# A change to a kernel

A Trainium2 kernel in raw Bass. Each change is traced through the code before it is run; then its result is given, and at the end why.

## The inputs

From the reference program:

~~~python
kernel_name = 'mk_gnn_resnorm_d2_gnn_r8_8e4340'
~~~

The reference program's inputs, by name, type and shape:

~~~text
x: float32 [6250, 256]
src: int32 [106250]
dst: int32 [106250]
edge_attr_256: float32 [106250, 256]
L0_gnn_W1: float32 [256, 256]
L0_gnn_b1: float32 [256]
L0_gnn_W2: float32 [256, 256]
L0_gnn_b2: float32 [256]
L0_gnn_bn1_gamma: float32 [256]
L0_gnn_bn1_beta: float32 [256]
L0_gnn_bn1_mean: float32 [256]
L0_gnn_bn1_var: float32 [256]
L0_gnn_bn2_gamma: float32 [256]
L0_gnn_bn2_beta: float32 [256]
L0_gnn_bn2_mean: float32 [256]
L0_gnn_bn2_var: float32 [256]
L1_gnn_W1m: float32 [256, 256]
L1_gnn_b1m: float32 [256]
L1_gnn_W2m: float32 [256, 256]
L1_gnn_b2m: float32 [256]
L1_gnn_W1u: float32 [256, 512]
L1_gnn_b1u: float32 [512]
L1_gnn_W2u: float32 [512, 256]
L1_gnn_b2u: float32 [256]
L1_gnn_gamma: float32 [256]
L1_gnn_beta: float32 [256]
~~~

## The kernel

This version passes the check below. Parts that the changes do not touch are left out, as marked.

~~~python
from contextlib import ExitStack
import numpy as np
import concourse.bass as bass
from concourse import mybir
ALU = mybir.AluOpType
ACT = mybir.ActivationFunctionType
AX_X = mybir.AxisListType.X
F32 = mybir.dt.float32
F32R = mybir.dt.float32r
I32 = mybir.dt.int32
P = 128
D = 256
KD = D // P
TILES = 8
PAIRS = TILES // 2
# ... lines 16 to 19 left out
ROUND = 16
PER_ROUND = ROUND // PAIRS
ERING = 8
AHEAD = 3
# ... lines 24 to 42 left out
def groups(eng, body, first, stop):
    for i in range(first):
        for q in range(PER_ROUND):
            body(i, q)
    with eng.Fori(0, stop - first) as r:
        for q in range(PER_ROUND):
            body(r + first, q)
def known(n):
    return isinstance(n, int)
def build(nc, x, xT, src, dst, edge, edgeT, w1T, w2T, w1m, w2mT, w1u, w2u, vt, vr, out):
# ... lines 53 to 55 left out
    G = -(-E // GROUP)
    T = G * TILES
    M = G * PAIRS
# ... lines 59 to 65 left out
    assert M == ROUND * C and G > full and KH == 2 * KD and G <= 512 and CHUNK % 2 == 0 and N % 2 == 0
    chunks = [(c * CHUNK, min(CHUNK, N - c * CHUNK)) for c in range(C)]
    need = [min(G, PER_ROUND * (c + 1) + 1) for c in range(C)]
# ... lines 69 to 81 left out
    def groups_needed(c):
        return need[c] if known(c) else PER_ROUND * c + PER_ROUND + 1
# ... lines 84 to 88 left out
    z_dram = nc.dram_tensor("z_scratch", [G, P, AHEAD * D], F32, kind="Internal").ap()
    with ExitStack() as ctx:
        def sb(name, shape, dt=F32):
            return ctx.enter_context(nc.sbuf_tensor(name, shape, dt))
        def sem(name):
            return ctx.enter_context(nc.semaphore(name))
        def sems(name, n):
            return [sem(f"{name}{i}") for i in range(n)]
        bank = [ctx.enter_context(nc.psum_tensor(f"bank{i}", [P, 512], F32)) for i in range(8)]
        acc = sb("acc", [P, KD + 1, NPAD])
        e_all = sb("e_all", [P, ERING, 2 * D])
        e_sb = [e_all[:, s, :].rearrange("p (t d) -> p t d", d=D) for s in range(ERING)]
        eT_sb = [e_all[:, s, 0:KD * (2 * P if s % PAIRS < 2 else P)].rearrange("p (k e) -> p k e", k=KD)
                 for s in range(ERING)]
        m_all = sb("m_all", [P, ROUND, 2, D + 4])
        m_sb = [m_all[:, s, :, 0:D] for s in range(ROUND)]
        with ExitStack() as first:
            def sb_first(name, shape):
                return first.enter_context(nc.sbuf_tensor(name, shape, F32))
            ez_sb = [sb_first(f"ez{s}", [P, KD, AHEAD * P]) for s in range(2)]
            zc_sb = [sb_first(f"zc{s}", [P, AHEAD * D]) for s in range(2)]
# ... lines 110 to 150 left out
        flat = node[:].rearrange("p i n -> p (i n)")
        dst_i = flat[:, 0:T].rearrange("p (g u) -> p g u", u=TILES).bitcast(I32)
        TB = -(-T // P)
        ends_f = [flat[:, (1 + i) * TB * P:(2 + i) * TB * P] for i in range(2)]
        ends_i = [e.bitcast(I32) for e in ends_f]
        w2mT_sb = node[:, 6, :].rearrange("p (k m) -> p k m", k=KD)
        w1u_sb = node[:, 7:9, :]
        b2u_row = node[0:1, 9, 0:D].rearrange("a (k p) -> a k p", k=KD)
        win_f, late = node[0:1, 10, 0:G], node[0:1, 10, 128:128 + G]
        assert 3 * TB * P <= 6 * 2 * D and G <= 128
        def vec(name, k):
            return vt_sb[:, VT.index(name), k:k + 1]
        def row(name, rows):
            i = len(VR) if name == "b2u" else VR.index(name)
            return vr_sb[0:rows, i, :].unsqueeze(1).broadcast_to([rows, BLK, D])
        dst_in, vt_in, consts_in, ends_in, lists_in = map(sem, ("dst_in", "vt_in", "consts_in", "ends_in", "lists_in"))
        src_first, src_rest = sem("src_first"), sem("src_rest")
        consts_made = sem("consts_made")
        tiny = sem("tiny")
        win_ready, win_spread, extent_ready, counted, general_made = map(
            sem, ("win_ready", "win_spread", "extent_ready", "counted", "general_made"))
        lists_float, lists_turned, lists_made, rows_spread = map(
            sem, ("lists_float", "lists_turned", "lists_made", "rows_spread"))
# ... lines 174 to 180 stand in the diff
        waited = sem("waited")
        gen_go, gen_added, gen_rel, gen_sel, gen_seg, gen_copied, gen_turned, gen_acc = map(
            sem, ("gen_go", "gen_added", "gen_rel", "gen_sel", "gen_seg", "gen_copied", "gen_turned", "gen_acc"))
        (xt_in, a_h, a_xc, a_f, a_z1, a_g, a_z2, a_t, a_u, a_uT, a_rs, a_x1, a_x1T, a_x1Ts, a_xab, a_y, a_yr, a_clear,
         a_dev, xab_out, y_out) = map(sem, (
            "xt_in", "a_h", "a_xc", "a_f", "a_z1", "a_g", "a_z2", "a_t", "a_u", "a_uT", "a_rs", "a_x1", "a_x1T",
            "a_x1Ts", "a_xab", "a_y", "a_yr", "a_clear", "a_dev", "xab_out", "y_out"))
        (xa_in, xb_in, b_q, b_v0, b_v, b_g0, b_g, b_w, b_r, b_s, b_nb, b_o, b_dev, o_out) = map(sem, (
            "xa_in", "xb_in", "b_q", "b_v0", "b_v", "b_g0", "b_g", "b_w", "b_r", "b_s", "b_nb", "b_o", "b_dev", "o_out"))
        block = ctx.enter_context(nc.Block())
        def first_edge(g):
            return E - GROUP if g >= full else g * GROUP
        def edge_rows(n):
            g, j = divmod(n, PAIRS)
            rows = edge[first_edge(g):first_edge(g) + GROUP, :].rearrange("(p u) d -> p u d", u=TILES)
            return rows[:, 2 * j:2 * j + 2, :]
        def edge_columns(g, first, last):
            e0 = first_edge(g)
            return edgeT[:, e0 + first * P:e0 + last * P].rearrange("(k p) e -> p k e", p=P)
        def ends(array, first, last):
            return array[first * GROUP:last * GROUP].rearrange("(g p u) -> p g u", p=P, u=TILES)
        def last_ends(array):
            return array[E - GROUP:E].rearrange("(p u) -> p u", u=TILES)
        def nodes_T(array, c):
            n0, w = chunks[c]
            return array.rearrange("(k p) n -> p k n", p=P)[:, :, n0:n0 + w]
        def node_rows(array, c):
            n0, w = chunks[c]
# ... lines 209 to 216 stand in the diff
            return 16 * (2 * i + s // ERING + 1)
        def e_used_again(i, s):
            each = 32 if s % PAIRS == 2 else 16
            return each * (2 * i) + each * (s // ERING + 1) + 16 * (M // ERING)
        def m_used(i):
            return 32 * i + 32
        def m_used_again(i):
            return 32 * i + 32 + 32 * (M // ROUND)
        def ez_used(i, q):
            return 32 * i + 16 * (q // 2 + 1)
        @block.sync
        def _(sp):
            sp.dma_start(src_p[:, 0:2, :], ends(src, 0, 2)).then_inc(src_first, 16)
            sp.dma_start(vt_sb[:], vt).then_inc(vt_in, 16)
            for n in range(ERING):
                sp.dma_start(e_sb[n], edge_rows(n)).then_inc(e_in[n], 16)
            sp.dma_start(w1m_sb[:], w1m.rearrange("(k p) m -> p k m", p=P)).then_inc(consts_in, 16)
            for g in range(2):
                sp.dma_start(ez_sb[g][:], edge_columns(g, TILES - AHEAD, TILES)).then_inc(ez_in[g], 16)
            for tile, array in ((w1T_sb, w1T), (w2T_sb, w2T), (w2mT_sb, w2mT), (w1u_sb, w1u), (w2u_sb, w2u)):
                sp.dma_start(tile[:], array.rearrange("(k p) m -> p k m", p=P)).then_inc(consts_in, 16)
            sp.dma_start(vr_sb[:, 0:len(VR), :], vr.partition_broadcast(P)).then_inc(consts_in, 16)
            sp.dma_start(b2u_row[:], vt[:, VT.index("b2u"):VT.index("b2u") + 1, :].rearrange("p a k -> a k p"),
                         allow_slow_non_contiguous=True).then_inc(consts_in, 16)
            sp.dma_start(src_p[:, 2:full, :], ends(src, 2, full)).then_inc(src_rest, 16)
            sp.dma_start(src_p[:, full, :], last_ends(src)).then_inc(src_rest, 16)
            def load_again(n):
                g, j = divmod(n, PAIRS)
                slot = n % ERING
                if j < 3:
                    sp.dma_start(eT_sb[slot], edge_columns(g, 2 * j, 2 * j + (2 if j < 2 else 1))).then_inc(e_in[slot], 16)
                if j == 2:
                    sp.wait_ge(z_out[g % 2], 16 * (g // 2 + 1))
                    sp.dma_start(e_all[:, slot, D:2 * D], z_dram[g, :, 0:D]).then_inc(e_in[slot], 16)
                if j == 3:
                    sp.dma_start(e_all[:, slot, :], z_dram[g, :, D:3 * D]).then_inc(e_in[slot], 16)
# ... lines 253 to 259 stand in the diff
                    sp.dma_start(ez_sb[(g + 1) % 2][:], edge_columns(g + 1, TILES - AHEAD, TILES)
                                 ).then_inc(ez_in[(g + 1) % 2], 16)
                if j == 3 and 1 <= g <= G:
                    sp.wait_ge(z_kept, g)
                    sp.dma_start(z_dram[g - 1], zc_sb[(g - 1) % 2][:]).then_inc(z_out[(g - 1) % 2], 16)
            def edges_second(n):
                g, j = divmod(n, PAIRS)
                if n + ERING < M:
                    if j < 3:
                        sp.wait_ge(z_made, 3 * g + j + 1)
                    if j >= 2:
                        sp.wait_ge(z_put, 2 * g + j - 1)
                    load_again(n + ERING)
            def node_a(i, s):
                if (c := due(A_AT, -10, i, s)) is not None:
                    if c:
                        sp.wait_ge(a_h, c)
                        sp.wait_ge(a_xc, c)
                    else:
                        sp.wait_ge(lists_made, 2)
                    sp.dma_start(xt_n[:, :, 0:chunks[c][1]], nodes_T(xT, c)).then_inc(xt_in, 16)
                if (c := due(A_AT, 18, i, s)) is not None:
                    rows = chunks[c][1] // 2
                    sp.wait_ge(a_xab, 2 * (c + 1))
                    sp.dma_start(node_rows(xa_dram, c), xa_n[0:rows, :, :]).then_inc(xab_out, 16)
                    sp.dma_start(node_rows(xb_dram, c), xb_n[0:rows, :, :]).then_inc(xab_out, 16)
                if (c := due(A_AT, 22, i, s)) is not None:
                    sp.wait_ge(a_yr, c + 1)
                    sp.dma_start(node_rows(y_dram, c), y_n[0:chunks[c][1] // 2, :, :]).then_inc(y_out, 16)
            def node_b(i, s):
                for offset, done, tile, array, loaded in ((0, b_r, xa_l, xa_dram, xa_in), (8, b_s, xb_l, xb_dram, xb_in)):
                    if (c := due(B_AT, offset, i, s)) is not None:
                        if c:
                            sp.wait_ge(done, c)
                        else:
                            sp.wait_ge(xab_out, 32 * C)
                        sp.dma_start(tile[0:chunks[c][1] // 2, :, :], node_rows(array, c)).then_inc(loaded, 16)
                if (c := due(B_AT, 35, i, s)) is not None:
# ... lines 298 to 304 stand in the diff
            is_general = sp.value_load(general[0:1, 0:1], min_val=0, max_val=1)
            with sp.If(is_general > 0):
                for n in range(PAIRS * (G + 1)):
                    edges_first(n)
                for n in range(A_END + 1):
                    node_a(*divmod(n, ROUND))
                prefill()
                for n in range(M):
                    edges_second(n)
                for n in range(B_END + 1):
                    node_b(*divmod(n, ROUND))
            with sp.Else():
                for n in range(A_END + 1):
                    edges_first(n)
                    node_a(*divmod(n, ROUND))
                prefill()
                for n in range(B_END + 1):
                    edges_second(n)
                    node_b(*divmod(n, ROUND))
            sp.wait_ge(o_out, 16 * C)
        @block.gpsimd
        def _(pool):
            def gather(table, sources, n):
                g, j = divmod(n, PAIRS)
                for t in range(2):
                    pool.indirect_dma_start(
                        out=m_sb[n % ROUND][:, t, :], out_offset=None, in_=table,
# ... lines 332 to 344 left out
            for n in range(2 * PAIRS, M):
# ... lines 346 to 348 left out
            pool.wait_ge(lists_made, 2)
            pool.wait_ge(pair_summed, M)
            pool.wait_ge(y_out, 16 * C)
            for n in range(M):
                if n >= ROUND:
                    pool.wait_ge(added, M + n - ROUND + 1)
                gather(y_dram, src_u, n)
        @block.scalar
        def _(act):
            whole = full * TILES
            blocks, left = divmod(whole, P)
            act.dma_start(win_i[:, 0:full], dst[0:full * GROUP].rearrange("(a g e) -> a g e", a=1, e=GROUP)[:, :, 0],
                          allow_slow_non_contiguous=True).then_inc(dst_in, 16)
            act.dma_start(win_i[:, full:G], dst[E - GROUP:E - GROUP + 1].rearrange("(a b) -> a b", a=1)
                          ).then_inc(dst_in, 16)
            act.dma_start(dst_i[:, full, :], last_ends(dst)).then_inc(dst_in, 16)
            act.dma_start(dst_i[:, 0:full, :], ends(dst, 0, full)).then_inc(dst_in, 16)
            for array, tile in ((src, ends_i[0]), (dst, ends_i[1])):
                act.dma_start(tile[:, 0:blocks * P].rearrange("t (b p) -> t b p", p=P),
                              array[0:blocks * P * P].rearrange("(b t p) -> t b p", t=P, p=P)).then_inc(lists_in, 16)
                act.dma_start(tile[0:left, blocks * P:(blocks + 1) * P],
                              array[blocks * P * P:whole * P].rearrange("(t p) -> t p", p=P)).then_inc(lists_in, 16)
                act.dma_start(tile[left:left + TILES, blocks * P:(blocks + 1) * P],
                              array[E - GROUP:E].rearrange("(t p) -> t p", p=P)).then_inc(lists_in, 16)
            act.wait_ge(acc_zero, 1)
            act.copy(acc[:], zero[:].unsqueeze(2).broadcast_to([P, KD + 1, NPAD])).then_inc(acc_zero, 1)
            act.wait_ge(w_fused, 1)
            for k in range(KD):
                act.copy(wmu_sb[:, k, :], bank[k][:]).then_inc(w_kept, 1)
# ... lines 378 to 383 stand in the diff
                    w = span(c)[1]
                    act.wait_ge(xt_in, 16 * c + 16)
                    if later(c):
                        act.wait_ge(a_u, c)
                    for k in range(KD):
                        last = act.activation(xc_n[:, k, 0:w], xt_n[:, k, 0:w], ACT.Identity, bias=bn_c[:, 1, k:k + 1])
                    last.then_inc(a_xc, 1)
                if (c := due(A_AT, 1, i, s)) is not None:
                    w = span(c)[1]
                    act.wait_ge(a_h, c + 1)
                    if later(c):
                        act.wait_ge(a_z1, c)
                    for k in range(KD):
                        last = act.activation(f_n[:, k, 0:w], h_n[:, k, 0:w], ACT.Identity,
                                              bias=bn_c[:, 0, k:k + 1], scale=bn_s[:, 0, k:k + 1])
                    last.then_inc(a_f, 1)
                if (c := due(A_AT, 4, i, s)) is not None:
                    w = span(c)[1]
                    act.wait_ge(a_z1, c + 1)
                    if later(c):
                        act.wait_ge(a_z2, c)
                    for k in range(KD):
                        last = act.activation(g_n[:, k, 0:w], node_bank(c, 0)[:, k * CHUNK:k * CHUNK + w], ACT.Gelu,
# ... lines 407 to 418 left out
                if (c := due(A_AT, 17, i, s)) is not None:
                    w = span(c)[1]
                    act.wait_ge(a_x1T, c + 1)
                    if later(c):
                        act.wait_ge(a_y, c)
                    act.copy(x1T_n[:, :, 0:w],
                             node_bank(c, 1)[:, 0:KD * CHUNK].rearrange("p (k n) -> p k n", n=CHUNK)[:, :, 0:w]
                             ).then_inc(a_x1Ts, 1)
            def node_b(i, s):
                for half, (offset, made, done) in enumerate(((4, b_v0, b_g0), (8, b_v, b_g))):
                    if (c := due(B_AT, offset, i, s)) is not None:
                        w = span(c)[1]
                        act.wait_ge(made, c + 1)
                        if later(c):
                            act.wait_ge(b_w, c)
                        for k in range(KD):
                            last = act.activation(g2_n[:, half, k, 0:w], bank[3][:, k * CHUNK:k * CHUNK + w],
                                                  ACT.Gelu, bias=vec(("b1u_lo", "b1u_hi")[half], k))
                        last.then_inc(done, 1)
                if (c := due(B_AT, 33, i, s)) is not None:
                    rows = span(c)[1] // 2
                    act.wait_ge(b_nb, c + 1)
                    if later(c):
                        act.wait_ge(o_out, 16 * c)
                    for b in range(BLK):
# ... lines 444 to 459 stand in the diff
                    act.wait_ge(taken, ROUND * i + s - ZBANKS + 1)
                lo = D if s % PAIRS == 2 else 0
                if lo:
                    act.wait_ge(z_made, 3 * (PER_ROUND * i + s // PAIRS) + 3)
                act.copy(z_bank(s)[:, lo:2 * D], e_all[:, s % ERING, lo:2 * D]).then_inc(z_put, 1)
            def gelu(i, s):
                act.wait_ge(added, M + ROUND * i + s + 1)
                if not (known(i) and ROUND * i + s < ZBANKS):
                    act.wait_ge(pair_summed, M + ROUND * i + s - ZBANKS + 1)
                act.activation(m_hi[s % ZBANKS][:], z_bank(s)[:], ACT.Gelu).then_inc(act_high, 1)
                act.activation(z_bank(s)[:], z_bank(s)[:], ACT.Gelu).then_inc(act_made, 1)
            def copy_sums(first, i, q):
                h = PER_ROUND * i + q
                act.wait_ge(pair_summed, first + PAIRS * h + PAIRS)
                if not (known(h) and first == 0 and h < 2):
                    act.wait_ge(sum_turned, first // PAIRS + h - 1)
                act.copy(sum_n[q % 2][:], bank[q % 2][0:WIN, 0:D + 1]).then_inc(sum_copied, 1)
# ... lines 477 to 489 stand in the diff
                if not known(i) or i * ROUND + s < M:
                    if j == 1:
                        put_z(i, s + 1, act_low)
                    gelu(i, s)
                    if j == 1:
                        put_z(i, s + 2, act_low)
                before = (i, q - 2) if q >= 2 else (i - 1, q - 2 + PER_ROUND)
                if j == 0 and (not known(i) or 0 <= PER_ROUND * before[0] + before[1] < G):
                    copy_sums(M, *before)
# ... lines 499 to 506 stand in the diff
                for j in range(PAIRS):
                    s = PAIRS * q + j
                    act.wait_ge(gen_added, ROUND * i + s + 1)
                    act.activation(m_sb[s], m_sb[s], ACT.Gelu).then_inc(act_made, 1)
            with act.If(is_general > 0):
                groups(act, relu_general, 1, C)
                rounds(act, node_a, *LOOP_A, A_END)
# ... lines 514 to 519 stand in the diff
        def _(pe):
            pe.wait_ge(win_ready, 1)
            pe.matmul(bank[7][:, 0:G], ones[0:1, :], win_f[:], start=True, stop=True).then_inc(win_spread, 1)
            pe.wait_ge(extent_ready, 1)
            pe.matmul(bank[6][:, 0:1], ones[:], extent[:, 2:3], start=True, stop=True).then_inc(counted, 1)
            pe.wait_ge(consts_made, 5)
            for i in range(2):
                pe.wait_ge(lists_float, i + 1)
                for b in range(TB):
                    tiles = min(P, T - b * P)
                    last = pe.transpose(bank[2 + 2 * i + b // 4][:, b % 4 * P:b % 4 * P + tiles],
                                        ends_f[i][0:tiles, b * P:(b + 1) * P], ident[0:tiles, 0:tiles])
                last.then_inc(lists_turned, 1)
            pe.wait_ge(consts_in, 16 * 8)
            pe.wait_ge(vt_in, 16)
            pe.wait_ge(general_made, 1)
            for i in range(KD):
                for k in range(KD):
                    pe.matmul(bank[i][:], w2mT_sb[:, k, i * P:(i + 1) * P], w1u_sb[:, k, :],
                              start=(k == 0), stop=(k == KD - 1))
            for k in range(KD):
                last = pe.matmul(bank[6][0:1, :], vec("b2m", k), w1u_sb[:, k, :], start=(k == 0), stop=(k == KD - 1))
            last.then_inc(w_fused, 1)
            pe.wait_ge(lists_made, 2)
            pe.matmul(bank[7][:, 0:D], ones[0:1, :], b2u_row[:].rearrange("a k p -> a (k p)"), start=True, stop=True
                      ).then_inc(rows_spread, 1)
            pe.wait_ge(w_kept, KD + 3)
            is_general = pe.value_load(general[0:1, 0:1], min_val=0, max_val=1)
            def dense(psum, weights, values, w):
                for i in range(KD):
                    for k in range(KD):
                        last = pe.matmul(psum[:, i * CHUNK:i * CHUNK + w], weights[:, k, i * P:(i + 1) * P],
                                         values[:, k, 0:w], start=(k == 0), stop=(k == KD - 1))
                return last
            def node_a(i, s):
# ... lines 555 to 561 stand in the diff
                if (c := due(A_AT, 5, i, s)) is not None:
                    pe.wait_ge(a_g, c + 1)
                    dense(node_bank(c, 0), w2T_sb, g_n, span(c)[1]).then_inc(a_z2, 1)
                if (c := due(A_AT, 9, i, s)) is not None:
                    rows = span(c)[1] // 2
                    pe.wait_ge(a_u, c + 1)
                    if later(c) and not (known(c) and c == C - 1):
                        pe.wait_ge(a_yr, c)
                    for b in range(BLK):
                        for k in range(KD):
                            last = pe.transpose(node_bank(c, 1)[0:rows, b * D + k * P:b * D + (k + 1) * P],
                                                u_n[:, k, b * rows:(b + 1) * rows], ident[:])
                    last.then_inc(a_uT, 1)
                if (c := due(A_AT, 15, i, s)) is not None:
                    rows = span(c)[1] // 2
                    pe.wait_ge(a_x1, c + 1)
                    for b in range(BLK):
                        for k in range(KD):
                            last = pe.transpose(node_bank(c, 1)[:, k * CHUNK + b * rows:k * CHUNK + (b + 1) * rows],
                                                x1_n[0:rows, b, k * P:(k + 1) * P], ident[0:rows, 0:rows])
                    last.then_inc(a_x1T, 1)
                if (c := due(A_AT, 18, i, s)) is not None:
                    rows = span(c)[1] // 2
# ... lines 585 to 590 left out
            def node_b(i, s):
                for half, (offset, made) in enumerate(((3, b_v0), (7, b_v))):
                    if (c := due(B_AT, offset, i, s)) is not None:
# ... lines 594 to 600 left out
                        for f in range(KD):
                            psum = bank[3][:, f * CHUNK:f * CHUNK + w]
# ... lines 603 to 608 left out
                for b in range(BLK):
                    if (c := due(B_AT, 11 + b, i, s)) is not None:
# ... lines 611 to 613 left out
                        for k in range(KH):
                            last = pe.matmul(bank[3][0:rows, b * D:(b + 1) * D],
# ... lines 616 to 620 left out
                for k in range(KD):
                    last = pe.matmul(psum[:, TURN + k * WIN:TURN + (k + 1) * WIN], sums[:, k * P:(k + 1) * P],
                                     ident[0:WIN, 0:WIN], start=True, stop=True, is_transpose=True, skip_group_check=True)
                if degrees:
                    last = pe.matmul(psum[:, TURN + KD * WIN:512], sums[:, D:D + 1].broadcast_to([WIN, P]),
                                     ident[0:WIN, 0:WIN], start=True, stop=True, skip_group_check=True)
                return last
            def tile_sums(psum, selection, slot, u):
                return pe.matmul(psum[:, 0:D + 1], selection[:, u, :].bitcast(F32), m_all[:, slot, u % 2, 0:D + 1],
                                 start=(u == 0), stop=(u == TILES - 1), skip_group_check=True)
            def sum_all_windows(h, q):
                pe.sem_inc(gen_go, 1)
                with pe.Fori(0, NW) as k:
                    n = h * NW + k
                    pe.wait_ge(gen_sel, n + 1)
                    pe.wait_ge(gen_acc, n + 1)
                    for u in range(TILES):
                        last = tile_sums(bank[0], sel[0], PAIRS * q + u // 2, u)
                    last.then_inc(gen_seg, 1)
                    pe.wait_ge(gen_copied, n + 1)
                    turn_sums(bank[0], sum_n[0], True).then_inc(gen_turned, 1)
                pe.wait_ge(gen_seg, (h + 1) * NW)
                pe.sem_inc(pair_summed, PAIRS)
# ... lines 644 to 657 stand in the diff
                pe.wait_ge(act_made, ROUND * i + s + 1)
                if j == 0:
                    pe.wait_ge(sel_made, g + 1)
                    if not (known(g) and g < 2):
                        pe.wait_ge(acc_done, g - 1)
                for u in (2 * j, 2 * j + 1):
                    last = tile_sums(bank[q % 2], sel[q % 2], s, u)
                last.then_inc(pair_summed, 1)
            def turn_group(first, i, q):
                h = first + PER_ROUND * i + q
                pe.wait_ge(sum_copied, h + 1)
                if first:
                    pe.wait_ge(acc_done, h)
                turn_sums(bank[2 if first else q % 2], sum_n[q % 2], first == 0).then_inc(sum_turned, 1)
            def product(i, s, taken):
                pe.wait_ge(e_in[s % ERING], e_used_again(i, s))
                if not (known(i) and ROUND * i + s < ZBANKS):
                    pe.wait_ge(taken, ROUND * i + s - ZBANKS + 1)
                for t in range(2 if s % PAIRS < 2 else 1):
                    for k in range(KD):
                        last = pe.matmul(z_bank(s)[:, t * D:(t + 1) * D], eT_sb[s % ERING][:, k, t * P:(t + 1) * P],
                                         w1m_sb[:, k, :], start=(k == 0), stop=(k == KD - 1))
                last.then_inc(z_made, 1)
            def sums_split(i, s):
                q, j = divmod(s, PAIRS)
                h = G + PER_ROUND * i + q
# ... lines 684 to 690 left out
                for t in range(2):
                    u = 2 * j + t
                    for part in (m_lo, m_hi):
                        last = pe.matmul(bank[q % 2][:, 0:D], sel[q % 2][:, u, :], part[s % ZBANKS][:, t * D:(t + 1) * D],
# ... lines 695 to 697 left out
            def first_pass(i, s):
                q, j = divmod(s, PAIRS)
                if not known(i) or i * ROUND + s < M:
# ... lines 701 to 703 left out
                before = (i, q - 1) if q else (i - 1, PER_ROUND - 1)
                if j == 1 and (not known(i) or 0 <= PER_ROUND * before[0] + before[1] < G):
                    turn_group(0, *before)
                node_a(i, s)
            def second_pass(i, s):
                q, j = divmod(s, PAIRS)
                if j < 3 and (not known(i) or i * ROUND + s < M):
                    product(i, s, act_low)
                earlier = (i, s - 4) if s >= 4 else (i - 1, s - 4 + ROUND)
                if not known(i) or 0 <= ROUND * earlier[0] + earlier[1] < M:
                    sums_split(*earlier)
                before = (i, 0) if q == 3 else (i - 1, q + 1)
                if j == 0 and (not known(i) or 0 <= PER_ROUND * before[0] + before[1] < G):
                    turn_group(G, *before)
                node_b(i, s)
            def sums_general(i, q):
                for a in range(AHEAD):
                    ahead(i, q, a)
                pe.wait_ge(act_made, ROUND * i + PAIRS * (q + 1))
                sum_all_windows(PER_ROUND * i + q, q)
            def products_general(i, q):
                for j in range(3):
                    product(i, PAIRS * q + j, gen_added)
                pe.wait_ge(act_made, M + ROUND * i + PAIRS * (q + 1))
                sum_all_windows(G + PER_ROUND * i + q, q)
            def banks_left():
                pe.wait_ge(a_t, C)
                pe.wait_ge(a_yr, C)
                pe.wait_ge(z_kept, G)
# ... lines 733 to 743 left out
        def _(dve):
# ... lines 745 to 754 left out
            def rsqrt_guess(y, v, t, variance):
                yield dve.tensor_scalar(v, variance, EPS, None, ALU.add)
                yield dve.tensor_scalar(t.bitcast(I32), v.bitcast(I32), 1, None, ALU.logical_shift_right)
                yield dve.tensor_scalar(y.bitcast(I32), t.bitcast(I32), -1.0, RSQRT_GUESS, ALU.mult, ALU.add)
            def newton(y, v, t):
                yield dve.tensor_tensor(t, y, y, ALU.mult)
                yield dve.scalar_tensor_tensor(out=t, in0=t, scalar=-0.5, in1=v, op0=ALU.mult, op1=ALU.mult)
                yield dve.scalar_tensor_tensor(out=y, in0=t, scalar=1.5, in1=y, op0=ALU.add, op1=ALU.mult)
# ... lines 763 to 788 left out
            dve.tensor_tensor(bn_c[:, 1, :], bn_t[:, 1, :], v["bn2_beta"], ALU.add).then_inc(bn_made, 1)
# ... lines 790 to 803 left out
            link(dve.tensor_copy(win_bc[:], bank[7][:, 0:G]))
# ... lines 805 to 814 left out
            dve.tensor_scalar(general[:], bank[6][:, 0:1], 1.0, None, ALU.min).then_inc(general_made, 1)
            if repeated:
                link(dve.tensor_tensor(rel_p[:, G - 1, :], rel_p[:, G - 1, :], repeat_p[:], ALU.add))
# ... lines 818 to 823 left out
            for i, to in enumerate((src_u, rel_u)):
                dve.wait_ge(lists_turned, i + 1)
                flat_to = to[:].rearrange("p g u -> p (g u)")
                dve.tensor_copy(flat_to[:, 0:4 * P], bank[2 + 2 * i][:])
                link(dve.tensor_copy(flat_to[:, 4 * P:T], bank[3 + 2 * i][:, 0:T - 4 * P]))
            link(from_window(rel_u))
            if repeated:
                link(dve.tensor_tensor(rel_u[:, G - 1, :], rel_u[:, G - 1, :], repeat_u[:], ALU.add))
            dve.sem_inc(lists_made, 2)
            dve.wait_ge(w_kept, KD + 1)
            dve.tensor_tensor(bmu_lo[:], bank[6][0:1, :], bmu_hi[:].bitcast(F32), ALU.subtract).then_inc(w_kept, 1)
            dve.wait_ge(rows_spread, 1)
            dve.tensor_copy(vr_sb[:, len(VR), :], bank[7][:, 0:D]).then_inc(w_kept, 1)
# ... lines 837 to 841 left out
            def selection(rel, first, i, q):
                h = first + PER_ROUND * i + q
                if not (known(h) and h < 2):
                    dve.wait_ge(pair_summed, PAIRS * h - PAIRS)
                g = PER_ROUND * i + q
                positions = rel[:, g, :] if known(g) else rel[:, bass.ds(g, 1), :].rearrange("p a u -> p (a u)")
                select(q % 2, positions.unsqueeze(2)).then_inc(sel_made, 1)
            def accumulate(psum, w, rows, done):
                at_w = acc[:, 0:rows, bass.ds(w, WIN)]
                dve.tensor_tensor(at_w, at_w, psum[:, TURN:TURN + rows * WIN].rearrange("p (k n) -> p k n", n=WIN),
                                  ALU.add).then_inc(done, 1)
            def accumulate_group(first, i, q, rows):
                h = first + PER_ROUND * i + q
                g = PER_ROUND * i + q
                w = dve.value_load(win_i[0:1, g:g + 1] if known(g) else win_i[0:1, bass.ds(g, 1)], min_val=0, max_val=N - 1)
                dve.wait_ge(sum_turned, h + 1)
                if not (known(h) and h < 1):
                    dve.wait_ge(acc_done, h)
                accumulate(bank[2 if first else q % 2], w, rows, acc_done)
            def all_windows(rel, first, i, q, rows):
                g = PER_ROUND * i + q
                h = first + g
                if not (known(h) and h < 1):
                    dve.wait_ge(acc_done, h)
                dve.tensor_tensor(rel_k[:], rel[:, bass.ds(g, 1), :].rearrange("p a u -> p (a u)"),
                                  win_bc[:, bass.ds(g, 1)].broadcast_to([P, TILES]), ALU.add).then_inc(gen_rel, 1)
                with dve.Fori(0, NW) as k:
                    n = h * NW + k
                    dve.wait_ge(gen_rel, h * (NW + 1) + k + 1)
                    select(0, rel_k[:].unsqueeze(2)).then_inc(gen_sel, 1)
                    dve.wait_ge(gen_sel, n + 1)
                    dve.tensor_scalar(rel_k[:], rel_k[:], float(-WIN), None, ALU.add).then_inc(gen_rel, 1)
                    dve.wait_ge(gen_seg, n + 1)
                    dve.tensor_copy(sum_n[0][:], bank[0][0:WIN, 0:D + 1]).then_inc(gen_copied, 1)
                    dve.wait_ge(gen_turned, n + 1)
                    accumulate(bank[0], k * WIN, rows, gen_acc)
# ... lines 878 to 886 stand in the diff
                if j < 3:
                    dve.wait_ge(z_made, 3 * g + j + 1)
                if j >= 2:
                    dve.wait_ge(z_put, 2 * g + j - 1)
                dve.wait_ge(m_in[s], m_used_again(i))
                z = z_bank(s)[:].rearrange("p (t d) -> p t d", d=D)
                dve.tensor_tensor(z if in_place else m_sb[s], z, m_sb[s], ALU.add).then_inc(done, 1)
            def low_part(i, s):
                dve.wait_ge(act_high, ROUND * i + s + 1)
                dve.wait_ge(act_made, M + ROUND * i + s + 1)
                dve.tensor_tensor(m_lo[s % ZBANKS][:], z_bank(s)[:], m_hi[s % ZBANKS][:].bitcast(F32), ALU.subtract
                                  ).then_inc(act_low, 1)
            def statistics(values, rows, at=0):
                for b in range(BLK):
                    last = dve.bn_stats(st_n[0:rows, b, :], values(b))
                yield last
                apart()
                for b in range(BLK):
                    last = dve.bn_aggr(mv_n[0:rows, at + b, :], st_n[0:rows, b, :])
                yield last
            def deviation(rows, first, at=slice(0, BLK)):
                y, v, t = rs_n[0:rows, at], ve_n[0:rows, at], nt_n[0:rows, at]
                if first:
# ... lines 910 to 917 left out
            def node_a(i, s):
                if (c := due(A_AT, 0, i, s)) is not None:
# ... lines 920 to 925 left out
                    dve.scalar_tensor_tensor(out=h_n[:, :, 0:w], in0=xt_n[:, :, 0:w], scalar=2.0,
                                             in1=acc[:, 0:KD, nodes(c)], op0=ALU.mult, op1=ALU.add).then_inc(a_h, 1)
# ... lines 928 to 942 left out
                if (c := due(A_AT, 7, i, s)) is not None:
# ... lines 944 to 946 left out
                    dve.tensor_tensor(h_n[:, :, 0:w],
                                      node_bank(c, 0)[:, 0:KD * CHUNK].rearrange("p (k n) -> p k n", n=CHUNK)[:, :, 0:w],
                                      h_n[:, :, 0:w], ALU.add).then_inc(a_t, 1)
                if (c := due(A_AT, 8, i, s)) is not None:
# ... lines 951 to 953 left out
                    for k in range(KD):
                        last = dve.scalar_tensor_tensor(out=u_n[:, k, 0:w], in0=h_n[:, k, 0:w], scalar=bn_s[:, 1, k:k + 1],
                                                        in1=xc_n[:, k, 0:w], op0=ALU.mult, op1=ALU.add)
# ... lines 957 to 971 left out
                for to, name, offset in ((xa_n, "b2u", 15), (xb_n, "beta", 16)):
                    if (c := due(A_AT, offset, i, s)) is not None:
# ... lines 974 to 977 left out
                        dve.tensor_tensor(to[0:rows, :, :], x1_n[0:rows, :, :], row(name, rows), ALU.add).then_inc(a_xab, 1)
                if (c := due(A_AT, 20, i, s)) is not None:
# ... lines 980 to 983 left out
                    dve.tensor_tensor(y_n[0:rows, :, :], node_bank(c, 1)[0:rows, :].rearrange("p (b d) -> p b d", d=D),
                                      row("b1m", rows), ALU.add).then_inc(a_yr, 1)
            def node_b(i, s):
# ... lines 987 to 995 left out
                if (c := due(B_AT, 13, i, s)) is not None:
# ... lines 997 to 1001 left out
                    dve.tensor_tensor(r_n[0:rows, :, :], bank[3][0:rows, :].rearrange("p (b d) -> p b d", d=D),
                                      xa_l[0:rows, :, :], ALU.add).then_inc(b_r, 1)
# ... lines 1004 to 1025 left out
                if (c := due(B_AT, 21, i, s)) is not None:
# ... lines 1027 to 1030 left out
                    for b in range(BLK):
                        last = dve.scalar_tensor_tensor(out=s_n[0:rows, b, :], in0=r_n[0:rows, b, :],
                                                        scalar=rs_n[0:rows, b:b + 1], in1=xb_l[0:rows, b, :],
                                                        op0=ALU.mult, op1=ALU.add)
# ... lines 1035 to 1044 left out
            def second_pass_general(i, q):
# ... lines 1046 to 1048 left out
                dve.sem_inc(added, PAIRS)
            def first_pass(i, s):
                q, j = divmod(s, PAIRS)
                if not known(i) or i * ROUND + s < M:
                    add_edges(i, s)
                before = (i, q - 1) if q else (i - 1, PER_ROUND - 1)
                if j == 3 and (not known(i) or 0 <= PER_ROUND * before[0] + before[1] < G):
                    accumulate_group(0, *before, KD + 1)
                after = (i, q + 1) if q + 1 < PER_ROUND else (i + 1, 0)
                if j == 2 and (not known(i) or PER_ROUND * after[0] + after[1] < G):
                    selection(rel_p, 0, *after)
                node_a(i, s)
            def second_pass(i, s):
                q, j = divmod(s, PAIRS)
                if not known(i) or i * ROUND + s < M:
                    add_rows(i, s, True, added)
                earlier = (i, s - 1) if s else (i - 1, ROUND - 1)
                if not known(i) or 0 <= ROUND * earlier[0] + earlier[1] < M:
                    low_part(*earlier)
                if j == 0 and (not known(i) or PER_ROUND * i + q < G):
                    selection(rel_u, G, i, q)
                before = (i, 0) if q == 3 else (i - 1, q + 1)
                if j == 1 and (not known(i) or 0 <= PER_ROUND * before[0] + before[1] < G):
                    accumulate_group(G, *before, KD)
# ... lines 1073 to 1114 left out
~~~

## The check

Each version is built for the chip and then run in the instruction-level simulator with its race detector on. The run must end, and the outputs must be finite and agree with the reference within bounds. A version can fail by a data race, a semaphore race, a deadlock, NaN or inf, wrong values, a read of memory that it has not written, or a refusal by the build. The simulator fills memory that was never written with NaN and refuses most reads of bytes that still belong to an earlier tile.

## Change 1, to the kernel above

~~~diff
--- before.py
+++ after.py
@@ -174,7 +174,8 @@
         bn_made, acc_zero, w_fused, w_kept = map(sem, ("bn_made", "acc_zero", "w_fused", "w_kept"))
         e_in, m_in = sems("e_in", ERING), sems("m_in", ROUND)
         ez_in, z_out = sems("ez_in", 2), sems("z_out", 2)
-        z_ahead, z_kept, z_put = map(sem, ("z_ahead", "z_kept", "z_put"))
+        z_ahead0, z_ahead, z_kept0, z_kept, z_put = map(sem, ("z_ahead0", "z_ahead", "z_kept0", "z_kept", "z_put"))
+        e_moved = sem("e_moved")
         added, act_made, act_high, act_low, z_made = map(sem, ("added", "act_made", "act_high", "act_low", "z_made"))
         sel_made, pair_summed, sum_copied, sum_turned, acc_done = map(
             sem, ("sel_made", "pair_summed", "sum_copied", "sum_turned", "acc_done"))
@@ -209,8 +210,9 @@
             return array[n0:n0 + w, :].rearrange("(b p) d -> p b d", b=BLK)
         def z_bank(s):
             return bank[4 + s % ZBANKS]
-        def ahead_bank(q):
-            return bank[4 + 2 * (q % 2):6 + 2 * (q % 2)]
+        def e_bank(s):
+            return bank[4 + s % 2]
+        ahead_bank = bank[6:8]
         def node_bank(c, i):
             return bank[(4 if known(c) and c == C - 1 else 2) + i]
         def e_used(i, s):
@@ -253,7 +255,7 @@
             def edges_first(n):
                 g, j = divmod(n, PAIRS)
                 if n + ERING < M:
-                    sp.wait_ge(added, n + 1)
+                    sp.wait_ge(e_moved, n + 1)
                     sp.dma_start(e_sb[n % ERING], edge_rows(n + ERING)).then_inc(e_in[n % ERING], 16)
                 if j == 0 and 1 <= g < G - 1:
                     sp.wait_ge(z_ahead, g)
@@ -298,7 +300,7 @@
                     sp.wait_ge(b_o, c + 1)
                     sp.dma_start(node_rows(out, c), o_n[0:chunks[c][1] // 2, :, :]).then_inc(o_out, 16)
             def prefill():
-                sp.wait_ge(added, M)
+                sp.wait_ge(e_moved, M)
                 for n in range(ERING):
                     load_again(n)
             sp.wait_ge(general_made, 1)
@@ -378,6 +380,7 @@
             act.copy(bmu_hi[:], bank[6][0:1, :]).then_inc(w_kept, 1)
             act.wait_ge(bn_made, 1)
             act.wait_ge(general_made, 1)
+            act.wait_ge(lists_made, 2)
             is_general = act.value_load(general[0:1, 0:1], min_val=0, max_val=1)
             def node_a(i, s):
                 if (c := due(A_AT, 0, i, s)) is not None:
@@ -444,16 +447,22 @@
                         last = act.activation(o_n[0:rows, b, :], s_n[0:rows, b, :], ACT.Identity,
                                               bias=nb_n[0:rows, b:b + 1], scale=rs_n[0:rows, BLK + b:BLK + b + 1])
                     last.then_inc(b_o, 1)
+            def move_edges(i, s):
+                act.wait_ge(e_in[s % ERING], e_used(i, s))
+                if not (known(i) and ROUND * i + s < 2):
+                    act.wait_ge(added, ROUND * i + s - 1)
+                act.copy(e_bank(s)[:], e_all[:, s % ERING, :]).then_inc(e_moved, 1)
             def relu(i, s):
                 act.wait_ge(added, ROUND * i + s + 1)
                 act.activation(m_sb[s], m_sb[s], ACT.Relu).then_inc(act_made, 1)
-            def keep_z(i, q):
-                act.wait_ge(z_ahead, PER_ROUND * i + q + 1)
+            def keep_two(i, q):
+                act.wait_ge(z_ahead0, PER_ROUND * i + q + 1)
                 if not (known(i) and PER_ROUND * i + q < 2):
                     act.wait_ge(z_out[q % 2], 32 * i + 16 * (q // 2))
-                first, second = ahead_bank(q)
-                act.copy(zc_sb[q % 2][:, 0:2 * D], first[:])
-                act.copy(zc_sb[q % 2][:, 2 * D:3 * D], second[:, 0:D]).then_inc(z_kept, 1)
+                act.copy(zc_sb[q % 2][:, 0:2 * D], ahead_bank[0][:]).then_inc(z_kept0, 1)
+            def keep_third(i, q):
+                act.wait_ge(z_ahead, PER_ROUND * i + q + 1)
+                act.copy(zc_sb[q % 2][:, 2 * D:3 * D], ahead_bank[1][:, 0:D]).then_inc(z_kept, 1)
             def put_z(i, s, taken):
                 act.wait_ge(e_in[s % ERING], e_used_again(i, s))
                 if not (known(i) and ROUND * i + s < ZBANKS):
@@ -477,13 +486,17 @@
             def first_pass(i, s):
                 if not known(i) or i * ROUND + s < M:
                     relu(i, s)
+                after = (i, s + 2) if s + 2 < ROUND else (i + 1, s + 2 - ROUND)
+                if not known(i) or ROUND * after[0] + after[1] < M:
+                    move_edges(*after)
                 q, j = divmod(s, PAIRS)
+                if j == 3 and (not known(i) or PER_ROUND * i + q < G):
+                    keep_two(i, q)
                 before = (i, q - 1) if q else (i - 1, PER_ROUND - 1)
                 if not known(i) or 0 <= PER_ROUND * before[0] + before[1] < G:
                     if j == 0:
+                        keep_third(*before)
                         copy_sums(0, *before)
-                    if j == 2:
-                        keep_z(*before)
                 node_a(i, s)
             def second_pass(i, s):
                 q, j = divmod(s, PAIRS)
@@ -499,8 +512,10 @@
                 node_b(i, s)
             def relu_general(i, q):
                 for j in range(PAIRS):
+                    move_edges(i, PAIRS * q + j)
                     relu(i, PAIRS * q + j)
-                keep_z(i, q)
+                keep_two(i, q)
+                keep_third(i, q)
             def gelu_general(i, q):
                 for j in range(2, PAIRS):
                     put_z(i, PAIRS * q + j, gen_added)
@@ -514,6 +529,8 @@
                 groups(act, gelu_general, 1, C)
                 rounds(act, node_b, *LOOP_B, B_END)
             with act.Else():
+                move_edges(0, 0)
+                move_edges(0, 1)
                 rounds(act, first_pass, *LOOP_A, A_END)
                 rounds(act, second_pass, *LOOP_B, B_END)
         @block.tensor
@@ -555,7 +572,7 @@
                 if (c := due(A_AT, 2, i, s)) is not None:
                     pe.wait_ge(a_f, c + 1)
                     if known(c) and c == C - 1:
-                        pe.wait_ge(z_kept, G)
+                        pe.wait_ge(added, M)
                     elif later(c):
                         pe.wait_ge(a_t, c)
                     dense(node_bank(c, 0), w1T_sb, f_n, span(c)[1]).then_inc(a_z1, 1)
@@ -644,14 +661,14 @@
             def ahead(i, q, a):
                 if a == 0:
                     pe.wait_ge(ez_in[q % 2], ez_used(i, q))
-                    if not (known(i) and PER_ROUND * i + q < 2):
-                        pe.wait_ge(z_kept, PER_ROUND * i + q - 1)
+                if a != 1 and not (known(i) and PER_ROUND * i + q < 1):
+                    pe.wait_ge(z_kept if a else z_kept0, PER_ROUND * i + q)
                 for k in range(KD):
-                    last = pe.matmul(ahead_bank(q)[a // 2][:, a % 2 * D:(a % 2 + 1) * D],
+                    last = pe.matmul(ahead_bank[a // 2][:, a % 2 * D:(a % 2 + 1) * D],
                                      ez_sb[q % 2][:, k, a * P:(a + 1) * P],
                                      w1m_sb[:, k, :], start=(k == 0), stop=(k == KD - 1))
-                if a == AHEAD - 1:
-                    last.then_inc(z_ahead, 1)
+                if a:
+                    last.then_inc(z_ahead if a == AHEAD - 1 else z_ahead0, 1)
             def sums(i, s):
                 q, j = divmod(s, PAIRS)
                 g = PER_ROUND * i + q
@@ -878,9 +895,10 @@
                 dve.wait_ge(gen_acc, (h + 1) * NW + 1)
                 dve.sem_inc(acc_done, 1)
             def add_edges(i, s):
-                dve.wait_ge(e_in[s % ERING], e_used(i, s))
+                dve.wait_ge(e_moved, ROUND * i + s + 1)
                 dve.wait_ge(m_in[s], m_used(i))
-                dve.tensor_tensor(m_sb[s], m_sb[s], e_sb[s % ERING], ALU.add).then_inc(added, 1)
+                dve.tensor_tensor(m_sb[s], e_bank(s)[:].rearrange("p (t d) -> p t d", d=D), m_sb[s], ALU.add
+                                  ).then_inc(added, 1)
             def add_rows(i, s, in_place, done):
                 q, j = divmod(s, PAIRS)
                 g = PER_ROUND * i + q
~~~

### Trace

1. The diff in order.
- Semaphores: `z_ahead0`, `z_kept0` and `e_moved` are new.
- Banks: `e_bank(s)` is bank 4 or 5; `ahead_bank` becomes the fixed pair 6, 7 instead of 4,5 / 6,7 by parity.
- SP: `edges_first` and `prefill` wait on `e_moved` instead of `added`.
- ACT prologue: a new `lists_made` wait.
- ACT: new `move_edges` (e_all to e_bank); `keep_z` is split into `keep_two` (bank 6) and `keep_third` (bank 7).
- ACT `first_pass`: moves two steps ahead, `keep_two` at j=3, `keep_third` at the next group's j=0. `relu_general` and the Else prologue get moves as well.
- PE: the last chunk waits `added` M instead of `z_kept` G; `ahead` has new waits and increments.
- DVE: `add_edges` reads the PSUM bank.

2. Are banks 4 and 5 free before the first move? In the setup, PE transposes into `bank[2 + 2 * i + b // 4]`, so i=1 uses banks 4 and 5. DVE copies them into `rel_u`, later work on `rel_u` passes through `link`, and only then comes `dve.sem_inc(lists_made, 2)`. The body of `link` is left out; DVE likely waits there for the copies, since `from_window(rel_u)` consumes them. ACT now waits `lists_made` 2 before any move. Could that wait stall the setup? The list work needs PE's transposes, which precede PE's wait for `w_kept`, and ACT has already issued its `w_kept` copies. No cycle.

3. Are banks 6 and 7 free before `ahead` for group 0? That call has no kept-wait (`< 1`). Bank 6 holds the fused bias row, read by ACT (`bmu_hi`) and DVE (`bmu_lo`); bank 7 is read into `vr_sb`. Each reader increments `w_kept`: 2 + 1 + 1 + 1 = 5 = KD+3, and PE waits for that. Closed.

4. The e_bank ring. Move n waits `added >= n-1` for n >= 2, so adds 0..n-2 have finished, and add n-2 is the previous reader of bank 4+n%2.
- n=0, 1: no wait, in the Else prologue.
- ACT step 0: relu(0) waits `added` 1, and move 2 waits `added` 1.
- Step 15 of round 0: after = (1, 1), n=17, waits `added` 16, and `e_in[1]` at 16*(2+0+1)=48. That is the third load of slot 1 (n=1, 9, 17). Correct.
- Last: step M-3 moves M-1; steps M-2 and M-1 are stopped by `< M`.

DVE add n waits `e_moved` n+1. ACT therefore writes one bank while DVE may read only the other, so the bank-collision rule in the Trainium skill's PSUM page is kept.

5. Does the dynamic loop ever move beyond M? `not known(i)` admits (i+1, 0) and (i+1, 1). The bounds in LOOP_A are left out. DVE's printed `selection` uses the same `not known(i)` admission for group 4*(i+1), which indexes `rel_p` and increments `sel_made`. That needs 4*(i+1) < G = 4C, hence round i+1 <= C-1, and entries 16*(i+1) and +1 are below M. The move has the same bound.

6. Is slot reuse in e_all still ordered? ACT is now the only first-pass reader. SP's reload of n+8 waits `e_moved` n+1, an increment carried by that copy. `prefill` waits `e_moved` M. An `e_in` count cannot run past the awaited value, since the next load of the slot follows the move. DVE no longer needs `e_in`; `e_moved` carries it.

7. The ahead banks, with group g numbers.
- PE a=0 writes bank 6 left half after `z_kept0 >= g`; a=1 writes the right half, queued behind it, and increments `z_ahead0` to g+1. The left half is complete before a=1's start clears bits, so no sum is lost.
- a=2 writes bank 7 after `z_kept >= g` and increments `z_ahead`.
- `keep_two(g)` waits `z_ahead0` g+1; `keep_third(g)` waits `z_ahead` g+1.
Each bank thus alternates strictly between PE and ACT. For g=1, a=0 waits `z_kept0` 1, a=2 waits `z_kept` 1. `z_ahead` still marks the end of use of `ez_sb`, as SP's reload wants.

8. zc_sb: `keep_two(g)` waits `z_out[g%2]` at 32*i+16*(q//2) = 16*(g//2), the store of group g-2. `keep_third(g)` follows on the same queue. SP stores after `z_kept` g; the earlier copy precedes on ACT, whose queue is strict FIFO by the Trainium skill's PSUM page. Closed.

9. Can the new waits form a cycle? PE `ahead(g, 0)`, at the earliest in PE step 4g, needs ACT step 4g-1. That step needs `added` 4g, so DVE step 4g-1, which needs moves from ACT step 4g-3. DVE's `accumulate_group(g-2)` there needs PE's turn at step 4(g-1)+1. All earlier. `keep_two(g)` at ACT 4g+3 needs PE a=1 and SP's store at step 4g-1, which waits `z_kept` g-1 from ACT step 4g-4. PE lines 701-703, placing `ahead`, are left out; a call at step j or j-1 of the same group closes either way, because relu(4g+3) comes before `keep_two(g)`. SP: ACT step n needs the load issued at SP step n-6; SP offset 22 waits on DVE offset 20, whose move needed the load of offset 12. No cycle.

10. The last node chunk uses banks 4 and 5. PE waits `added` M before writing bank 4; all DVE reads, and therefore all ACT writes, are over. Bank 5 follows later on the same queue. The last chunk needs all G groups summed, so its step follows every add and does not block them. `banks_left` waits `a_t`, `a_yr` and `z_kept` G before the second pass, covering banks 4 to 7.

11. Does second-pass `put_z(0, 3)` reach bank 7 too early? It has no taken-wait. Bank 7's last reader is `keep_third(G-1)`, which waited on PE's last write; `put_z(0, 3)` waits `e_in`, whose load SP issues in `prefill`, after its wait on `z_kept` G for the last store. Closed.

12. The general branch: each j moves then relus. Move n waits `added` n-1, satisfied by the previous relu's wait. PE runs its three `ahead` calls before `act_made`, needing the keeps of group g-1 and the `ez_in` load. Both keeps run after the four relus. SP keeps pace through `e_moved`. It closes.

13. Legality: ACT writes fp32 `[P,512]` into one bank. DVE's add has one PSUM tensor input and one SBUF input, and `(t d)` with d=256 matches e_sb's layout. Output equals in1 element for element. Three more semaphores fit, and no SBUF is added.

14. Forecast: no fault found. The riskiest new access is ACT's write of `e_bank(s)` while DVE drains the same pair; `act.wait_ge(added, ROUND * i + s - 1)` closes it, with `lists_made` closing the first use. The remaining doubt lies in the omitted PE lines 701-703 and the loop bounds.

Verdict before the run: it passes the check (chance of passing: 88 in 100).

### Result

The version passed the check. It also gave the right result on a Trainium2 chip.

## Why change 1 passed

A near version failed with a data race:

~~~text
PsumBankConflict: PSUM bank conflict (core 0): Activation WRITE(bank4) and the earlier DVE READ(bank4) both use PSUM bank 4, partitions 0-31, and nothing orders them: the earlier instruction is DVE instruction #77 and engine Activation is only synchronized with DVE instructions through #74.
Prior Instruction I-16554 : DVE TensorCopy wait:S[lists_turned]>=2 out=[dt.float32@rel_u_set:[[832, 128], [1, 512]]] in=[dt.float32@bank4_set:[[512, 128], [1, 512]]] 
Current Instruction I-12032 : ACT TensorCopy wait:S[e_in0]>=16 out=[dt.float32@bank4_set:[[512, 128], [1, 512]]] in=[dt.float32@e_all_set:[[4096, 128], [1, 512]]]  update:S[e_moved]++1
~~~

From that version to this one:

~~~diff
--- before.py
+++ after.py
@@ -381,4 +381,5 @@
             act.wait_ge(bn_made, 1)
             act.wait_ge(general_made, 1)
+            act.wait_ge(lists_made, 2)
             is_general = act.value_load(general[0:1, 0:1], min_val=0, max_val=1)
             def node_a(i, s):
~~~

The easiest place to break is the first move. In the Else branch, `move_edges(0, 0)` skips the `added` wait, because its index is below 2, and waits only on `e_in`, which says that the edges have landed. It then writes `e_bank(0)`, bank 4. Setup still used that bank: PE transposed the second list into it, and DVE reads it with `dve.tensor_copy(flat_to[:, 0:4 * P], bank[2 + 2 * i][:])` at i=1.

`act.wait_ge(lists_made, 2)` orders the two. DVE issues `dve.sem_inc(lists_made, 2)` after the copies and later `link`-ed work on `rel_u`; the body of `link` is left out.

The near version lacks only that line. Its message names the pair: a DVE copy into `rel_u_set` from bank 4, after `lists_turned` >= 2, and the ACT copy that waits only for `e_in0` and updates `e_moved`. ACT knew DVE only through #74, and the read is #77. The earlier waits, `bn_made` and `general_made`, are for DVE instructions that come before the list copies. Which instruction is #74 the printed lines do not show, since ACT's wait for `w_fused` also carries what PE had waited for, and DVE lines 818 to 823 are left out.

The rule is in the message and in the Trainium skill's PSUM page: two engines on one bank and quadrant need an order, whatever the address. From the third move on, `act.wait_ge(added, ROUND * i + s - 1)` keeps ACT off a bank that DVE still reads.

The trace in hindsight. The forecast was right. Step 2 decided it: it found the setup use of banks 4 and 5 and the wait that closes it, which the near run confirms; step 4 closed the steady ring. Step 2 leaned on the omitted body of `link`, step 5 on inferred bounds of LOOP_A, step 9 on a guess about where PE calls `ahead`, step 10 on the omitted A_AT, and step 11 on the omitted ZBANKS. Step 9 also left out the `z_kept` wait of a=2, met by `keep_third` at ACT step 4g. The pass shows no deadlock or race on the path the test ran; the printed lines do not say whether the general branch of step 12 was taken, so that branch stays not run as far as shown.

To carry over. When a copy from another engine starts to fill PSUM banks that setup also used, find the last setup reader of each bank and check that the first, unguarded copies wait for a signal issued after that read has completed, since a semaphore for the source data says nothing about the bank unless its load was issued after a wait that covers that read.
